# A change to a kernel

A Trainium2 kernel in raw Bass. Each change is traced through the code before it is run; then its result is given, and at the end why.

## The inputs

From the reference program:

~~~python
kernel_name = 'mk_early_fusion_d2_tok_img512_r4_0c64f0'
~~~

The reference program's inputs, by name, type and shape:

~~~text
x: float32 [64, 3, 176, 208]
txt: float32 [64, 128, 128]
L0_tok_W: float32 [128, 768]
L0_tok_b: float32 [128]
L0_tok_cls_token: float32 [1, 1, 128]
L0_tok_pos_emb: float32 [1, 144, 1]
L0_attn_Wq: float32 [128, 128]
L0_attn_bq: float32 [128]
L0_attn_Wk: float32 [128, 128]
L0_attn_bk: float32 [128]
L0_attn_Wv: float32 [128, 128]
L0_attn_bv: float32 [128]
L0_attn_Wo: float32 [128, 128]
L0_attn_bo: float32 [128]
L0_attn_gamma: float32 [128]
L0_attn_beta: float32 [128]
L0_ffn_Wr: float32 [8, 128]
L0_ffn_br: float32 [8]
L0_ffn_W1: float32 [8, 128, 256]
L0_ffn_b1: float32 [8, 256]
L0_ffn_W2: float32 [8, 256, 128]
L0_ffn_b2: float32 [8, 128]
L1_attn_Wq: float32 [128, 128]
L1_attn_Wk: float32 [128, 128]
L1_attn_Wv: float32 [128, 128]
L1_attn_Wg: float32 [128, 8]
L1_attn_Wo: float32 [128, 128]
L1_attn_bo: float32 [128]
L1_ffn_Wg: float32 [128, 16]
L1_ffn_bg: float32 [16]
L1_ffn_We: float32 [16, 128, 128]
L1_ffn_be: float32 [16, 128]
~~~

## The kernel

This version passes the check below. Parts that the changes do not touch are left out, as marked.

~~~python
import concourse.bass as bass
from concourse import mybir
from contextlib import ExitStack
B = 64
D = 128
PATCHES = 143
LX = PATCHES + 1
TXT = 128
L = LX + TXT
KC = 768 // 128
H = 8
DH = D // H
T = L // H
HALF = L // 2
E1 = 8
HID = 256
# ... lines 17 to 19 left out
FW = 3 * FK + D
RT = -(-L // 3)
TILES = ((0, 0), (1, RT), (2, L - RT))
KT = ((0, RT), (RT, RT), (2 * RT, L - 2 * RT))
SUB = 32
# ... lines 25 to 31 stand in the diff
BLOCKS = len(PAIRED) * DH
ROWS = BLOCKS + PARTS
VECS = ("tok_b", "cls", "bq", "bk", "bv", "bo", "gamma", "beta", "bo1") + tuple(f"b1_{i}" for i in range(2 * E1))
NV = len(VECS)
class Chain:
    def __init__(self, eng, s, per_round):
        self.eng, self.s, self.per_round, self.n, self.r = eng, s, per_round, 0, 0
    def start(self, r):
        self.n, self.r = 0, r
    def link(self, ins):
        self.n += 1
        ins.then_inc(self.s, 1)
        self.eng.wait_ge(self.s, self.r * self.per_round + self.n)
    def end(self):
# ... lines 46 to 51 stand in the diff
    ALU = mybir.AluOpType
# ... lines 53 to 55 left out
    with ctx:
        def sb(name, shape, dt=f32):
            return ctx.enter_context(nc.sbuf_tensor(name, shape, dt))
        def sem(name):
            return ctx.enter_context(nc.semaphore(name))
# ... lines 61 to 64 left out
        wr_s = sb("wr_s", [128, E1])
        br_s = sb("br_s", [128, E1])
        w1_s = sb("w1_s", [128, E1, HID])
        w2_s = sb("w2_s", [128, E1, 2, D])
        b2_s = sb("b2_s", [E1, D])
        wp_s = sb("wp_s", [128, 3 * D + H])
        ident_s = sb("ident_s", [128, 128])
        tri_s = sb("tri_s", [128, E1, E1])
        erow_s = sb("erow_s", [E1, E1, 128])
# ... lines 74 to 81 left out
        xb = sb("xb", [128, KC, PATCHES])
# ... lines 83 to 88 stand in the diff
        diag = sb("diag", [RT, 2, 3, RT])
# ... lines 90 to 102 left out
        den = sb("den", [128, L])
# ... lines 104 to 111 stand in the diff
        cmp1 = sb("cmp1", [RT, 3, E1, E1])
# ... lines 113 to 119 stand in the diff
        x3 = sb("x3", [128, L])
# ... lines 121 to 126 left out
        P = ctx.enter_context(nc.psum_tensor("P1", [128, 8, 512], f32))
# ... lines 128 to 131 left out
        consts_set = sem("consts_set")
# ... lines 133 to 138 stand in the diff
        k_mm = sem("k_mm")
        v_mm = sem("v_mm")
        q_out = sem("q_out")
        k_out = sem("k_out")
        v_out = sem("v_out")
# ... lines 144 to 158 left out
        ctx_out = sem("ctx_out")
# ... lines 160 to 165 stand in the diff
        z2_ready = sem("z2_ready")
        h1_ready = sem("h1_ready")
# ... lines 168 to 172 left out
        combT_ready = sem("combT_ready")
        up_mm = sem("up_mm")
        gelu_done = sem("gelu_done")
        bc_mm = sem("bc_mm")
        hs_ready = sem("hs_ready")
        down_mm = sem("down_mm")
        h2_ready = sem("h2_ready")
        h2_stored = sem("h2_stored")
        proj_mm = sem("proj_mm")
        proj_out = sem("proj_out")
        feat_ready = sem("feat_ready")
# ... lines 184 to 186 left out
        class Norm:
            def __init__(self, name, half):
# ... lines 189 to 196 left out
                self.bc_mm = sem(name + "_bc_mm")
                self.ready = sem(name + "_ready")
        ln1, lny, ln2, ln3 = Norm("ln1", 0), Norm("lny", 1), Norm("ln2", 1), Norm("ln3", 0)
        loads = [(tokw_s, tok_w), (vec_s, vecs), (wqkv_s, wqkv), (wo_s, wo), (wr_s, wr), (br_s, br), (w1_s, w1),
                 (w2_s, w2), (b2_s, b2), (wp_s, wp), (ident_s, ident), (tri_s, tri), (erow_s, expert_rows),
                 (pos_s, pos)]
# ... lines 203 to 229 stand in the diff
                                 qkvT[j * DH:(j + 1) * DH, 2, :].rearrange("d (h t) -> d h t", h=H)).then_inc(v_stored, 16)
                sp.wait_ge(parts_ready, b + 1)
                for j in range(H):
# ... lines 233 to 238 stand in the diff
                for a, dst in ((0, qs), (1, ks)):
                    for n, pair in enumerate(PAIRED):
# ... lines 241 to 283 stand in the diff
        @block.tensor
        def _(pe):
            mm = nc.tensor.matmul
            def mean(n, src):
                mm(P[:, 6, 0:L], mean_w[:, :], src, start=True, stop=True).then_inc(n.mean_mm, 1)
            def variance(n, b):
                pe.wait_ge(n.squared, b + 1)
                for t, s in TILES:
                    last = mm(P[0:RT, 7, t:t + 1], sq[:, n.half, s:s + RT], mean_w[:, 0:1], start=True, stop=True)
                last.then_inc(n.var_mm, 1)
            def spread(n, b):
                pe.wait_ge(n.diag_ready, b + 1)
                for t, s in TILES:
# ... lines 297 to 349 stand in the diff
                    mean(lny, y1[:, :])
                elif k == 3:
# ... lines 352 to 374 stand in the diff
                        last = mm(P[0:nk, a, t * HALF:(t + 1) * HALF], qs[0:BLOCKS, h, k0:k0 + nk],
# ... lines 376 to 386 left out
            def values(b, h):
                pe.wait_ge(probs, b * H + h + 1)
                if h:
                    pe.wait_ge(ctx_out, b * H + h)
                for t, (k0, nk) in enumerate(KT):
# ... lines 392 to 402 stand in the diff
                pe.wait_ge(hs_ready, b * E1 + e + 1)
                for k in range(2):
                    last = mm(P[:, 5, 0:L], w2_s[:, e, k, :], hs[:, e % 2, k, :],
                              start=False, stop=(e == E1 - 1 and k == 1))
                last.then_inc(down_mm, 1)
            def maxima(b, h):
# ... lines 409 to 411 left out
                for t, (k0, nk) in enumerate(KT):
                    last = mm(P[0:PARTS, 5, k0:k0 + nk], nparts[0:nk, h % 2, t, :], ident_h[0:nk, 0:nk],
                              start=True, stop=True)
# ... lines 415 to 427 stand in the diff
                                c = (h * 3 + t) * (DH + 1)
# ... lines 429 to 433 left out
                    for h in range(H):
                        if heads and h + 1 < H:
# ... lines 436 to 474 stand in the diff
        @block.scalar
        def _(act):
            A = nc.scalar.activation
            def squares(n, b):
                act.wait_ge(n.centred, b + 1)
                A(sq[:, n.half, :], xc[:, n.half, :], ACT.Square).then_inc(n.squared, 1)
# ... lines 481 to 497 stand in the diff
                act.wait_ge(proj_mm, b * 3 + t + 1)
                src = P[0:RT, 6 + t % 2, :]
                kq = src[:, 0:2 * D].rearrange("p (a h d) -> p a h d", a=2, h=H)
                A(relu[:, t, :, :, 0:DH], kq, ACT.Relu)
                A(relu[:, t, :, :, DH:PHI], kq, ACT.Relu, scale=-1.0)
# ... lines 503 to 520 stand in the diff
                    deviation(lny, b)
# ... lines 522 to 537 stand in the diff
                    act.wait_ge(ctx_stored, b * 16)
                A(ctxu[:, :, h * T:(h + 1) * T], P[0:DH + 1, 4, 0:L].rearrange("p (j t) -> p j t", j=H),
                  ACT.Copy).then_inc(ctx_out, 1)
            def row(b, h):
                act.wait_ge(max_tr, b * H + h + 1)
                A(qs[BLOCKS:ROWS, h, :], P[0:PARTS, 5, 0:L], ACT.Copy).then_inc(max_row, 1)
            def gelu(b, e):
                act.wait_ge(up_mm, b * E1 + e + 1)
                if e >= 2:
                    act.wait_ge(hs_ready, b * E1 + e - 1)
                for k in range(2):
                    A(gl[:, e % 2, k, :], P[:, 2 * (e % 2) + k, 0:L], ACT.Gelu,
# ... lines 550 to 564 stand in the diff
                            act.wait_ge(st_mm, i * H + h + 1)
# ... lines 566 to 589 stand in the diff
            V = nc.vector
            mid = Chain(dve, router_step, ROUTER_STEPS)
            mem = Chain(dve, feature_step, FEATURE_STEPS)
            tops = Chain(dve, max_step, MAX_STEPS * H)
            split = Chain(dve, part_step, PART_STEPS)
            def centre(n, src, b):
                dve.wait_ge(n.mean_mm, b + 1)
                V.tensor_tensor(xc[:, n.half, :], src, P[:, 6, 0:L], ALU.subtract).then_inc(n.centred, 1)
            def invert(n, b):
                dve.wait_ge(n.sd_ready, b + 1)
                V.reciprocal(rstd[:, n.half, :], sd[:, n.half, :]).then_inc(n.rstd_ready, 1)
# ... lines 601 to 604 left out
            def scaled(n, dst, b):
# ... lines 606 to 623 stand in the diff
                    if known(b, 1):
                        dve.wait_ge(parts_ready, b)
# ... lines 626 to 643 stand in the diff
                g = bta[:, :, :].unsqueeze(3)
                if k == 1:
                    mem.start(b)
                    dve.wait_ge(proj_out, (b + 1) * 3)
                    mem.link(V.tensor_tensor(prod[:, :, :, 0:1], r[:, :, :, 0:1], r[:, :, :, PHI - 1:PHI], ALU.mult))
                elif k in (2, 4):
                    q = slice((k // 2 - 1) * H, k // 2 * H)
                    mem.link(V.tensor_tensor(prod[:, :, q, 1:PHI], r[:, :, q, 1:PHI], r[:, :, q, 0:PHI - 1], ALU.mult))
                elif k in (5, 6):
                    q = slice((k - 5) * H, (k - 4) * H)
                    mem.link(V.tensor_reduce(fsum[:, :, q], prod[:, :, q, :], AX.X, ALU.add))
                elif k == 7:
                    mem.link(V.tensor_scalar(fsum[:, :, :], fsum[:, :, :], 1e-6, None, ALU.add))
                    mem.link(V.reciprocal(fsum[:, :, :], fsum[:, :, :]))
                    mem.link(V.tensor_scalar(bta[:, :, :], bta[:, :, :], 0.5, 0.5, ALU.mult, ALU.add))
                    if known(b, 1):
                        dve.wait_ge(feat_stored, b * 48)
                elif k == 8:
                    for a in range(2):
                        c = 2 * FK * a
                        f = V.tensor_tensor(feat[:, :, c:c + FK].rearrange("p t (h f) -> p t h f", h=H),
                                            prod[:, :, a * H:(a + 1) * H, :],
                                            fsum[:, :, a * H:(a + 1) * H].unsqueeze(3).to_broadcast([RT, 3, H, PHI]),
                                            ALU.mult)
                        mem.link(f)
                elif k == 9:
                    mem.link(V.tensor_tensor(feat[:, :, FK:2 * FK].rearrange("p t (h f) -> p t h f", h=H),
                                             feat[:, :, 0:FK].rearrange("p t (h f) -> p t h f", h=H),
                                             g.to_broadcast([RT, 3, H, PHI]), ALU.mult))
                elif k == 10:
# ... lines 674 to 684 stand in the diff
                    dve.wait_ge(wo_mm, b + 1)
                    V.scalar_tensor_tensor(y1[:, :], P[:, 6, 0:L], vec("bo"), xn1[:, p, :], ALU.add, ALU.add)\
                     .then_inc(y1_ready, 1)
                elif k == 2:
                    dve.wait_ge(y1_ready, b + 1)
                    centre(lny, y1[:, :], b)
                elif k == 4:
                    invert(lny, b)
                elif k == 5:
# ... lines 694 to 715 stand in the diff
                    mid.link(V.tensor_tensor(ex[:, :, :], ex[:, :, :], r8[:, :].unsqueeze(2).to_broadcast([RT, 3, E1]),
# ... lines 717 to 719 left out
                    mid.link(V.tensor_tensor(cmp1[:, :, :, :], other, mine, ALU.is_gt))
                    mid.link(V.tensor_tensor(cmp2[:, :, :, :], other, mine, ALU.is_equal))
# ... lines 722 to 728 left out
            def maximum(b, h):
# ... lines 730 to 737 left out
                tops.link(V.tensor_copy(part[0], nmx[:, :]))
                tops.link(V.tensor_tensor(nleft[:, :], nmx[:, :], part[0], ALU.subtract))
                tops.link(V.tensor_copy(part[1], nleft[:, :]))
                tops.link(V.tensor_tensor(part[2], nleft[:, :], part[1], ALU.subtract))
                if h == H - 1:
# ... lines 743 to 750 stand in the diff
                        V.tensor_copy(vaug[:, :, :, :], P[0:RT, 5, 0:H * 3 * (DH + 1)].rearrange(
                            "p (h t d) -> p h t d", h=H, t=3)).then_inc(vaug_ready, 1)
                    for h in range(H):
# ... lines 754 to 782 stand in the diff
            V.memset(ks[BLOCKS:ROWS, :, :], 1.0).then_inc(consts_set, 1)
# ... lines 784 to 788 left out
            V.tensor_scalar(pos_s[:, 1:LX], pos_s[:, 1:LX], vec("tok_b"), None, ALU.add).then_inc(pos_ready, 1)
            V.tensor_scalar(h0[:, :, 0:1], pos_s[:, 0:1].unsqueeze(1).to_broadcast([128, 2, 1]), vec("cls"), None,
# ... lines 791 to 797 stand in the diff
    f32 = mybir.dt.float32
    ALU = mybir.AluOpType
    ACT = mybir.ActivationFunctionType
    NSUB = -(-L // SUB)
    LAST = (L - SUB) // 2
    ctx = ExitStack()
    with ctx:
        def sb(name, shape, dt=f32):
            return ctx.enter_context(nc.sbuf_tensor(name, shape, dt))
        def sem(name):
            return ctx.enter_context(nc.semaphore(name))
# ... lines 809 to 823 left out
        P = ctx.enter_context(nc.psum_tensor("P2", [128, 8, 512], f32))
# ... lines 825 to 856 left out
        def _(sp):
            def at(b):
                return b if isinstance(b, int) else sp.snap(b)
            def sub(n, p0):
                quads = [at(p0 + 4 * c) for c in range(QUADS)]
                for c in range(QUADS):
                    if c >= 2 or known(n, 1):
                        sp.wait_ge(kqt_ready, n * PAIRS + 4 * (c - 1))
                    for k in range(2):
                        sp.dma_start(kin[B * k:B * k + B, c % 2, :, :],
                                     feat_v[k][:, bass.ds(quads[c], 4), 0:3 * FK]).then_inc(k_loaded[c % 2], 16)
                if known(n, 1):
                    sp.wait_ge(r2_ready, n * QUADS)
                for k in range(2):
                    sp.dma_start(vin[B * k:B * k + B, :, :],
                                 feat_v[k][:, bass.ds(quads[0], PAIRS), 3 * FK:FW]).then_inc(v_loaded, 16)
# ... lines 873 to 885 left out
        def _(pe):
            mm = nc.tensor.matmul
# ... lines 888 to 1006 left out
        def _(act):
            A = nc.scalar.activation
            def sub(n):
# ... lines 1010 to 1024 left out
                for i in range(0, 2 * NT, 2):
                    act.wait_ge(low_tr, n * 2 * NT + i + 1)
                    A(low[:, 4 * (i // 2):4 * (i // 2) + 4, 0:3:2, :],
                      P[:, 4 + i % 4, :].rearrange("p (t k s) -> p t k s", t=4, k=2)[:, :, :, 0:SUB],
                      ACT.Copy, scale=-1.0).then_inc(low_even, 1)
                for i in range(0, NT, 2):
                    act.wait_ge(inv_tr, n * NT + i + 1)
                    A(invT[:, :, 4 * i:4 * i + 4].rearrange("p q t -> p t q"),
                      P[:, 4 + i % 4, :].rearrange("p (t q) -> p t q", t=4), ACT.Copy).then_inc(invT_even, 1)
                def take_u1(c):
                    act.wait_ge(u1_mm, n * QUADS + c + 1)
                    A(u1[:, c % 2, :, :].rearrange("p a n -> p (a n)"), P[:, c % 2, :], ACT.Copy).then_inc(u1_ready, 1)
                def take_u2(c):
                    act.wait_ge(u2_mm, n * QUADS + c + 1)
                    A(u2[:, c % 2, :, :].rearrange("p a n -> p (a n)"), P[:, c % 2, :], ACT.Copy).then_inc(u2_ready, 1)
# ... lines 1040 to 1049 left out
        def _(dve):
            V = nc.vector
            chain = Chain(dve, solve_step, SOLVE_STEPS)
            def sub(n):
# ... lines 1054 to 1070 left out
                for s in range(SUB - 1):
# ... lines 1072 to 1075 left out
                    ins = V.tensor_tensor(inv[:, below, :, 0:s + 1], inv[:, below, :, 0:s + 1],
# ... lines 1077 to 1106 left out
def experts_out(nc, read_d, h2_d, vecs, wo1, wg, bg, we, be, ident, expert_numbers, out):
# ... lines 1108 to 1114 left out
    with ctx:
        def sb(name, shape, dt=f32):
            return ctx.enter_context(nc.sbuf_tensor(name, shape, dt))
        def sem(name):
            return ctx.enter_context(nc.semaphore(name))
# ... lines 1120 to 1131 left out
        h2 = sb("h2b", [128, GRP, L])
# ... lines 1133 to 1152 left out
        P = ctx.enter_context(nc.psum_tensor("P3", [128, 8, 512], f32))
# ... lines 1154 to 1187 left out
        def _(sp):
            def at(b):
                return b if isinstance(b, int) else sp.snap(b)
# ... lines 1191 to 1195 left out
            def load_h2(first):
                sp.dma_start(h2[:, :, :], h2_d[bass.ds(first, GRP)].rearrange("o p n -> p o n")).then_inc(h2_in, 16)
# ... lines 1198 to 1216 left out
        def _(pe):
            mm = nc.tensor.matmul
            def group(r):
# ... lines 1220 to 1226 left out
                for u in range(GRP):
                    pe.wait_ge(rf_ready, r * GRP + u + 1)
                    mm(P[:, 2 * u, 0:L], wo1_s[:, :], rf[:, u, :], start=True, stop=True).then_inc(wo1_mm, 1)
                for u in range(GRP):
                    pe.wait_ge(h3_ready, r * GRP + u + 1)
                    mm(P[:, 2 * u, 0:L], mean3[:, :], h3[:, u, :], start=True, stop=True).then_inc(mean_mm, 1)
# ... lines 1233 to 1247 left out
                mm(P[:, 3, 0:GRP], ones3[0:1, :], gate[:, :], start=True, stop=True).then_inc(gate_mm, 1)
                for u in range(GRP):
                    pe.wait_ge(wsel_ready, r * GRP + u + 1)
                    mm(P[:, 2 * u, 0:L], wsel[:, u, :], x4[:, u, :], start=True, stop=True).then_inc(y_mm, 1)
# ... lines 1252 to 1257 left out
        def _(act):
            A = nc.scalar.activation
            def group(r):
                for u in range(GRP):
                    act.wait_ge(read_tr, r * GRP + u + 1)
                    A(rf[:, u, :], P[:, 2 * u, 0:L], ACT.Copy).then_inc(rf_ready, 1)
                for u in range(GRP):
                    act.wait_ge(centred, r * GRP + u + 1)
                    A(sq[:, u, :], xc[:, u, :], ACT.Square).then_inc(squared, 1)
                for u in range(GRP):
                    act.wait_ge(var_mm, r * GRP + u + 1)
                    A(sd[:, u, :], P[0:RT, 2 * u + 1, 0:3], ACT.Sqrt, bias=eps3[0:RT, :]).then_inc(sd_ready, 1)
                act.wait_ge(sc_ready, r + 1)
                A(sc[:, :, :], sc[:, :, :], ACT.Exp).then_inc(sc_exp, 1)
                act.wait_ge(gate_mm, r + 1)
                A(gcol[:, :], P[:, 3, 0:GRP], ACT.Copy).then_inc(gcol_ready, 1)
                for u in range(GRP):
                    e = act.value_load(best[0:1, u:u + 1], min_val=0, max_val=E2 - 1)
                    act.wait_ge(gcol_ready, r + 1)
                    A(wsel[:, u, :], we_s[:, bass.ds(e * D, D)], ACT.Copy, scale=gcol[:, u:u + 1]).then_inc(wsel_ready, 1)
                    A(bsel[:, u:u + 1], be_s[:, bass.ds(e, 1)], ACT.Copy, scale=gcol[:, u:u + 1]).then_inc(bsel_ready, 1)
# ... lines 1279 to 1284 left out
        def _(dve):
            V = nc.vector
            chain = Chain(dve, gate_step, GATE_STEPS)
            def group(r):
# ... lines 1289 to 1298 left out
                for u in range(GRP):
                    dve.wait_ge(sd_ready, r * GRP + u + 1)
                    V.reciprocal(rstd[:, u, :], sd[:, u, :]).then_inc(rstd_ready, 1)
# ... lines 1302 to 1309 left out
                V.tensor_reduce(msum[:, :], x4[:, :, :], AX.X, ALU.add).then_inc(msum_ready, GRP)
# ... lines 1311 to 1337 left out
            V.memset(mean3[:, :], 1.0 / D).then_inc(consts3_set, 1)
# ... lines 1339 to 1400 left out
~~~

## The check

Each version is built for the chip and then run in the instruction-level simulator with its race detector on. The run must end, and the outputs must be finite and agree with the reference within bounds. A version can fail by a data race, a semaphore race, a deadlock, NaN or inf, wrong values, a read of memory that it has not written, or a refusal by the build. The simulator fills memory that was never written with NaN and refuses most reads of bytes that still belong to an earlier tile. The race detector takes semaphore waits and drains, with what follows from them, as order. Queue order serves between TensorE's matmuls and transposes, except in the row-tile case below; on another engine it does not order a compute instruction's write after an earlier compute instruction's read, whatever the distance. It also counts as data races, when nothing orders them, two engines on one PSUM bank and 32-partition quadrant, reads included; two matmuls from different row tiles of one tiling mode into one bank and quadrant; and two Pool instructions in which different Q7 cores both read or both write the same 16 partitions, the cores being counted from each operand's start partition. A wait on an engine's compute instruction covers its earlier compute instructions. Most reads of SBUF or PSUM bytes last written under another tensor's name are refused, padding included.

## Change 1, to the kernel above

~~~diff
--- before.py
+++ after.py
@@ -25,7 +25,7 @@
 PAIRS = 16
 QUADS = PAIRS // 4
 GRP = 4
-ROUTER_STEPS, FEATURE_STEPS, SOLVE_STEPS, GATE_STEPS = 11, 11, 2 * (SUB - 1), 10
+ROUTER_STEPS, FEATURE_STEPS, SOLVE_STEPS, GATE_STEPS = 10, 11, 2 * (SUB - 1), 10
 MAX_STEPS, PART_STEPS = 5, 3
 PARTS = 3
 PAIRED = ((0, 0), (0, 1), (0, 2), (1, 0), (1, 1), (2, 0))
@@ -46,6 +46,8 @@
         assert self.n == self.per_round, (self.n, self.per_round)
 def known(b, least):
     return not isinstance(b, int) or b >= least
+def there(b):
+    return not isinstance(b, int) or 0 <= b < B
 def images(nc, x, txt, tok_w, pos, vecs, wqkv, wo, wr, br, w1, w2, b2, wp, ident, tri, expert_rows, h2_d, feat_d):
     f32 = mybir.dt.float32
     bf16 = mybir.dt.bfloat16
@@ -83,6 +85,7 @@
         h0 = sb("h0", [128, 2, L])
         xn1 = sb("xn1", [128, 2, L])
         xc = sb("xc", [128, 2, L])
+        text = sb("text", [128, TXT])
         sq = sb("sq", [128, 2, L])
         sd = sb("sd", [RT, 2, 3])
         rstd = sb("rstd", [RT, 2, 3])
@@ -104,8 +107,8 @@
         y1 = sb("y1", [128, L])
         z1 = sb("z1", [128, L])
         z2 = sb("z2", [128, L])
-        h1 = sb("h1", [128, L])
-        x2 = sb("x2", [128, L])
+        h1 = sb("h1", [128, 2, L])
+        x2 = sb("x2", [128, 2, L])
         lg = sb("lg", [RT, 3, E1])
         ex = sb("ex", [RT, 3, E1])
         r8 = sb("r8", [RT, 3])
@@ -113,7 +116,7 @@
         cmp2 = sb("cmp2", [RT, 3, E1, E1])
         rank = sb("rank", [RT, 3, E1])
         comb = sb("comb", [RT, 3, E1])
-        combT = sb("combT", [E1, L])
+        combT = sb("combT", [E1, 2, L])
         gl = sb("gl", [128, 2, 2, L])
         hs = sb("hs", [128, 2, 2, L])
         h2 = sb("h2", [128, L])
@@ -133,6 +136,7 @@
         pos_ready = sem("pos_ready")
         x_in = sem("x_in")
         txt_in = sem("txt_in")
+        text_ready = sem("text_ready")
         tok_mm = sem("tok_mm")
         h0_ready = sem("h0_ready")
         q_mm = sem("q_mm")
@@ -160,6 +164,7 @@
         ctx_stored = sem("ctx_stored")
         cfm_in = sem("cfm_in")
         den_in = sem("den_in")
+        den_ready = sem("den_ready")
         cfm_ready = sem("cfm_ready")
         wo_mm = sem("wo_mm")
         y1_ready = sem("y1_ready")
@@ -203,27 +208,22 @@
         NSET = 8
         block = ctx.enter_context(nc.Block())
         def schedule(round_):
-            round_(0, 0, with_features=False, tail=False, experts=False, project=False)
-            round_(1, 1, with_features=False, project=False)
-            round_(2, 0, with_features=False)
-            round_(3, 1)
-            round_(4, 0)
+            for i in range(5):
+                round_(i, i % 2)
             with round_.eng.Fori(5, B - 2, 2) as i:
                 round_(i, 1)
                 round_(i + 1, 0)
-            round_(B - 1, 1, start=False)
-            round_(B, 0, heads=False, start=False)
-            round_(B + 1, 1, heads=False, start=False, tail=False, experts=False)
-            round_(B + 2, 0, heads=False, start=False, tail=False, experts=False, project=False)
+            for i in range(B - 1, B + 4):
+                round_(i, i % 2)
         @block.sync
         def _(sp):
             def at(b):
                 return b if isinstance(b, int) else sp.snap(b)
             def load_x(b):
                 sp.dma_start(xb[:, :, :], x[bass.ds(b, 1)].rearrange("o p c n -> p (o c) n")).then_inc(x_in, 16)
-            def load_txt(b, p):
-                sp.dma_start(h0[:, p, LX:L], txt[bass.ds(b, 1)].rearrange("o p n -> p (o n)")).then_inc(txt_in, 16)
-            def relayout(b):
+            def load_text(b):
+                sp.dma_start(text[:, :], txt[bass.ds(b, 1)].rearrange("o p n -> p (o n)")).then_inc(txt_in, 16)
+            def store_qkv(b):
                 sp.wait_ge(v_out, b + 1)
                 for j in range(H):
                     sp.dma_start(v_d[:, :, j * T:(j + 1) * T],
@@ -233,6 +233,7 @@
                     sp.dma_start(qk_d[:, :, :, :, j * T:(j + 1) * T].rearrange("d a c h t -> d (a c) h t"),
                                  parts[j * DH:(j + 1) * DH, :, :, :].rearrange("d a c (h t) -> d (a c) h t", h=H))\
                       .then_inc(qk_stored, 16)
+            def load_qkv(b):
                 sp.wait_ge(v_stored, (b + 1) * 16 * H)
                 sp.dma_start(vd[1:DH + 1, :, :], v_d).then_inc(v_in, 16)
                 sp.wait_ge(qk_stored, (b + 1) * 16 * H)
@@ -241,43 +242,40 @@
                         sp.dma_start(dst[n * DH:(n + 1) * DH, :, :], qk_d[:, a, pair[a], :, :]).then_inc(qk_in, 16)
             class Round:
                 eng = sp
-                def __call__(self, i, p, with_features=True, heads=True, tail=True, experts=True, start=True,
-                             project=True):
-                    ahead, behind, last = at(i + 1), at(i - 1), at(i - 3)
-                    if start:
+                def __call__(self, i, p):
+                    ahead, behind, last = at(i + 1), at(i - 2), at(i - 4)
+                    if there(i + 1):
                         sp.wait_ge(tok_mm, i + 1)
                         load_x(ahead)
-                    if start and known(i, 1):
-                        if tail:
-                            sp.wait_ge(h1_ready, i)
-                        load_txt(ahead, 1 - p)
-                    if heads:
-                        if tail and not start:
+                        sp.wait_ge(text_ready, i + 1)
+                        load_text(ahead)
+                        store_qkv(i + 1)
+                    if there(i):
+                        if there(i - 1):
                             sp.wait_ge(h1_ready, i)
                         sp.wait_ge(ctx_out, (i + 1) * H)
                         sp.dma_start(ctx_d.rearrange("j d n -> d j n"), ctxu[:, :, :]).then_inc(ctx_stored, 16)
+                        if there(i + 1):
+                            load_qkv(i + 1)
                         sp.wait_ge(ctx_stored, (i + 1) * 16)
                         sp.dma_start(cfm[:, :], ctx_d[:, 1:DH + 1, :]).then_inc(cfm_in, 16)
                         sp.dma_start(den[:, :], ctx_d[:, 0:1, :].to_broadcast([H, DH, L])).then_inc(den_in, 16)
-                    if start:
-                        relayout(i + 1)
-                    if with_features:
-                        sp.wait_ge(feat_ready, i - 2)
+                    if there(i - 4):
+                        sp.wait_ge(feat_ready, i - 3)
                         for t, s in TILES:
                             r = 2 * RT - s if t == 2 else 0
                             sp.dma_start(feat_d[bass.ds(last, 1), s + r:s + RT, :].rearrange("o p n -> (o p) n"),
                                          feat[r:RT, t, :]).then_inc(feat_stored, 16)
-                    if experts:
-                        sp.wait_ge(h2_ready, i)
+                    if there(i - 2):
+                        sp.wait_ge(h2_ready, i - 1)
                         sp.dma_start(h2_d[bass.ds(behind, 1)].rearrange("o p n -> p (o n)"), h2[:, :])\
                           .then_inc(h2_stored, 16)
             for dst, src in loads:
                 sp.dma_start(dst[:], src).then_inc(consts_in, 16)
             load_x(0)
-            load_txt(0, 0)
-            sp.wait_ge(txt_in, 16)
-            load_txt(1, 1)
-            relayout(0)
+            load_text(0)
+            store_qkv(0)
+            load_qkv(0)
             schedule(Round())
             sp.wait_ge(h2_stored, B * 16)
             sp.wait_ge(feat_stored, B * 48)
@@ -297,53 +295,33 @@
                     last = mm(P[:, 7, s:s + RT], ones_s[0:RT, :], diag[:, n.half, t, :], start=True, stop=True)
                 last.then_inc(n.bc_mm, 1)
             def begin(k, b, p):
-                if k == 0:
+                if k == 7:
                     pe.wait_ge(x_in, (b + 1) * 16)
                     for c in range(KC):
                         last = mm(P[:, 6, 0:PATCHES], tokw_s[:, c, :], xb[:, c, :], start=(c == 0), stop=(c == KC - 1))
                     last.then_inc(tok_mm, 1)
-                elif k == 1:
+                elif k == 8:
                     pe.wait_ge(h0_ready, b + 1)
-                    pe.wait_ge(txt_in, (b + 1) * 16)
+                    pe.wait_ge(text_ready, b + 1)
                     mean(ln1, h0[:, p, :])
-                elif k == 2:
+                elif k == 9:
                     variance(ln1, b)
-                elif k == 4:
+                elif k == 11:
                     spread(ln1, b)
-                elif k == 5:
+                elif k == 12:
                     pe.wait_ge(ln1.ready, b + 1)
                     mm(P[:, 6, 0:L], wqkv_s[:, 0, :], xn1[:, p, :], start=True, stop=True).then_inc(q_mm, 1)
                     mm(P[:, 7, 0:L], wqkv_s[:, 1, :], xn1[:, p, :], start=True, stop=True).then_inc(k_mm, 1)
-                elif k == 6:
+                elif k == 13:
                     pe.wait_ge(q_out, b + 1)
                     mm(P[:, 6, 0:L], wqkv_s[:, 2, :], xn1[:, p, :], start=True, stop=True).then_inc(v_mm, 1)
-            def finish(k, b, after_begin):
-                if k == 7:
-                    pe.wait_ge(h2_ready, b + 1)
-                    if after_begin:
-                        pe.wait_ge(v_out, b + 4)
-                    else:
-                        pe.wait_ge(proj_out, b * 3)
-                    mean(ln3, h2[:, :])
-                elif k == 8:
-                    if after_begin:
-                        pe.wait_ge(k_out, b + 4)
-                    variance(ln3, b)
-                elif k == 10:
-                    spread(ln3, b)
-                elif k == 11:
-                    pe.wait_ge(ln3.ready, b + 1)
-                    for t in range(2):
-                        mm(P[0:RT, 6 + t, 0:3 * D + H], x3[:, t * RT:(t + 1) * RT], wp_s[:, :],
-                           start=True, stop=True).then_inc(proj_mm, 1)
-                elif k == 12:
-                    pe.wait_ge(proj_out, b * 3 + 1)
-                    mm(P[0:RT, 6, 0:3 * D + H], x3[:, L - RT:L], wp_s[:, :], start=True, stop=True).then_inc(proj_mm, 1)
-            def middle(k, b):
+            def attend(k, b):
                 if k == 1:
                     pe.wait_ge(cfm_ready, b + 1)
-                    if known(b, 2):
-                        pe.wait_ge(proj_out, (b - 1) * 3)
+                    if known(b, 1):
+                        pe.wait_ge(combT_ready, b)
+                    if known(b, 3):
+                        pe.wait_ge(proj_out, (b - 2) * 3)
                     mm(P[:, 6, 0:L], wo_s[:, :], cfm[:, :], start=True, stop=True).then_inc(wo_mm, 1)
                 elif k == 2:
                     pe.wait_ge(y1_ready, b + 1)
@@ -352,23 +330,48 @@
                     variance(lny, b)
                 elif k == 5:
                     spread(lny, b)
-                elif k == 8:
+            def route(k, b, p, after_begin):
+                if k == 0:
                     pe.wait_ge(h1_ready, b + 1)
-                    mean(ln2, h1[:, :])
-                elif k == 9:
+                    if after_begin:
+                        pe.wait_ge(v_out, b + 3)
+                        pe.wait_ge(k_out, b + 3)
+                    mean(ln2, h1[:, p, :])
+                elif k == 1:
                     variance(ln2, b)
-                elif k == 11:
+                elif k == 3:
                     spread(ln2, b)
-                elif k == 12:
+                elif k == 4:
                     pe.wait_ge(ln2.ready, b + 1)
                     for t, s in TILES:
-                        last = mm(P[0:RT, 7, t * E1:(t + 1) * E1], x2[:, s:s + RT], wr_s[:, :], start=True, stop=True)
+                        last = mm(P[0:RT, 7, t * E1:(t + 1) * E1], x2[:, p, s:s + RT], wr_s[:, :],
+                                  start=True, stop=True)
                     last.then_inc(router_mm, 1)
-                elif k == 15:
+                elif k == 7:
                     pe.wait_ge(comb_ready, b + 1)
                     for t, s in TILES:
                         last = nc.tensor.transpose(P[0:E1, 6, s:s + RT], comb[:, t, :], ident_s[0:RT, 0:RT])
                     last.then_inc(comb_tr, 1)
+            def finish(k, b, after_route):
+                if k == 8:
+                    pe.wait_ge(h2_ready, b + 1)
+                    if after_route:
+                        pe.wait_ge(combT_ready, b + 3)
+                    elif known(b, 1):
+                        pe.wait_ge(proj_out, b * 3)
+                    mean(ln3, h2[:, :])
+                elif k == 9:
+                    variance(ln3, b)
+                elif k == 11:
+                    spread(ln3, b)
+                elif k == 12:
+                    pe.wait_ge(ln3.ready, b + 1)
+                    for t in range(2):
+                        mm(P[0:RT, 6 + t, 0:3 * D + H], x3[:, t * RT:(t + 1) * RT], wp_s[:, :],
+                           start=True, stop=True).then_inc(proj_mm, 1)
+                elif k == 13:
+                    pe.wait_ge(proj_out, b * 3 + 1)
+                    mm(P[0:RT, 6, 0:3 * D + H], x3[:, L - RT:L], wp_s[:, :], start=True, stop=True).then_inc(proj_mm, 1)
             def scores(b, h):
                 for a in range(2):
                     for t, (k0, nk) in enumerate(KT):
@@ -392,11 +395,11 @@
                     last = mm(P[0:DH + 1, 4, 0:L], vaug[0:nk, h, t, :], pT[0:nk, h % 2, t, :],
                               start=(t == 0), stop=(t == 2))
                 last.then_inc(pv_mm, 1)
-            def up(b, e):
+            def up(b, e, p):
                 if e >= 2:
                     pe.wait_ge(gelu_done, b * 2 * E1 + 2 * (e - 1))
                 for k in range(2):
-                    last = mm(P[:, 2 * (e % 2) + k, 0:L], w1_s[:, e, k * D:(k + 1) * D], x2[:, :],
+                    last = mm(P[:, 2 * (e % 2) + k, 0:L], w1_s[:, e, k * D:(k + 1) * D], x2[:, p, :],
                               start=True, stop=True)
                 last.then_inc(up_mm, 1)
             def down(b, e):
@@ -415,13 +418,13 @@
                 last.then_inc(max_tr, 1)
             class Round:
                 eng = pe
-                def __call__(self, i, p, with_features=True, heads=True, tail=True, experts=True, start=True,
-                             project=True):
+                def __call__(self, i, p):
+                    heads, experts = there(i), there(i - 2)
                     if heads:
                         pe.wait_ge(qk_in, (i + 1) * 16 * 2 * len(PAIRED))
                         pe.wait_ge(v_in, (i + 1) * 16)
-                        if known(i, 2):
-                            pe.wait_ge(h2_ready, i - 1)
+                        if known(i, 3):
+                            pe.wait_ge(h2_ready, i - 2)
                         scores(i, 0)
                         for h in range(H):
                             for t, (k0, nk) in enumerate(KT):
@@ -436,39 +439,43 @@
                             scores(i, h + 1)
                         if heads and h:
                             values(i, h - 1)
-                        if tail:
-                            middle(2 * h, i - 1)
+                        if there(i - 1):
+                            attend(2 * h, i - 1)
+                        if there(i + 1):
+                            begin(2 * h, i + 1, 1 - p)
                         if heads and h + 1 < H:
                             maxima(i, h + 1)
                         if heads:
                             shifted(i, h)
-                        if tail:
-                            middle(2 * h + 1, i - 1)
+                        if there(i - 1):
+                            attend(2 * h + 1, i - 1)
+                        if there(i + 1):
+                            begin(2 * h + 1, i + 1, 1 - p)
                     if heads:
                         values(i, H - 1)
                     if experts:
-                        up(i - 1, 0)
-                        pe.wait_ge(combT_ready, i)
+                        up(i - 2, 0, p)
+                        pe.wait_ge(combT_ready, i - 1)
                         if heads:
                             pe.wait_ge(ctx_out, (i + 1) * H)
-                        mm(P[:, 5, 0:L], b2_s[:, :], combT[:, :], start=True, stop=False)
+                        mm(P[:, 5, 0:L], b2_s[:, :], combT[:, p, :], start=True, stop=False)
                     for e in range(E1):
                         if experts:
                             if e + 1 < E1:
-                                up(i - 1, e + 1)
+                                up(i - 2, e + 1, p)
                             if e:
-                                down(i - 1, e - 1)
-                            mm(P[:, 4, 0:L], erow_s[:, e, :], combT[:, :], start=True, stop=True).then_inc(bc_mm, 1)
+                                down(i - 2, e - 1)
+                            mm(P[:, 4, 0:L], erow_s[:, e, :], combT[:, p, :], start=True, stop=True).then_inc(bc_mm, 1)
                         for k in (2 * e, 2 * e + 1):
-                            if start:
-                                begin(k, i + 1, 1 - p)
-                            if project:
-                                finish(k, i - 2, start)
+                            if there(i - 1):
+                                route(k, i - 1, 1 - p, there(i + 1))
+                            if there(i - 3):
+                                finish(k, i - 3, there(i - 1))
                     if experts:
-                        down(i - 1, E1 - 1)
+                        down(i - 2, E1 - 1)
             pe.wait_ge(consts_in, 16 * len(loads))
             pe.wait_ge(consts_set, NSET)
-            for k in range(7):
+            for k in range(7, 16):
                 begin(k, 0, 0)
             pe.wait_ge(v_out, 1)
             schedule(Round())
@@ -481,17 +488,22 @@
             def deviation(n, b):
                 act.wait_ge(n.var_mm, b + 1)
                 A(sd[:, n.half, :], P[0:RT, 7, 0:3], ACT.Sqrt, bias=eps_s[0:RT, :]).then_inc(n.sd_ready, 1)
-            def begin(k, b):
-                if k == 1:
+            def begin(k, b, p):
+                if k == 7:
+                    act.wait_ge(txt_in, (b + 1) * 16)
+                    if known(b, 2):
+                        act.wait_ge(h1_ready, b - 1)
+                    A(h0[:, p, LX:L], text[:, :], ACT.Copy).then_inc(text_ready, 1)
+                elif k == 8:
                     squares(ln1, b)
-                elif k == 2:
+                elif k == 9:
                     deviation(ln1, b)
-                elif k == 5:
+                elif k == 12:
                     act.wait_ge(q_mm, b + 1)
                     A(qkvT[:, 0, :], P[:, 6, 0:L], ACT.Identity, bias=vec("bq")).then_inc(q_out, 1)
                     act.wait_ge(k_mm, b + 1)
                     A(qkvT[:, 1, :], P[:, 7, 0:L], ACT.Identity, bias=vec("bk")).then_inc(k_out, 1)
-                elif k == 6:
+                elif k == 13:
                     act.wait_ge(v_mm, b + 1)
                     A(qkvT[:, 2, :], P[:, 6, 0:L], ACT.Identity, bias=vec("bv")).then_inc(v_out, 1)
             def take(b, t):
@@ -503,18 +515,18 @@
                 A(val[:, t, :, :], src[:, 2 * D:3 * D].rearrange("p (h d) -> p h d", h=H), ACT.Copy)
                 A(bta[:, t, :], src[:, 3 * D:3 * D + H], ACT.Tanh, scale=0.5).then_inc(proj_out, 1)
             def finish(k, b):
-                if k == 7:
+                if k == 8:
                     squares(ln3, b)
-                elif k == 8:
+                elif k == 9:
                     deviation(ln3, b)
-                elif k == 11:
+                elif k == 12:
                     if known(b, 1):
                         act.wait_ge(feat_ready, b)
                     take(b, 0)
                     take(b, 1)
-                elif k == 12:
+                elif k == 13:
                     take(b, 2)
-            def middle(k, b):
+            def attend(k, b):
                 if k == 2:
                     squares(lny, b)
                 elif k == 3:
@@ -522,16 +534,17 @@
                 elif k == 5:
                     act.wait_ge(lny.ready, b + 1)
                     A(z2[:, :], z1[:, :], ACT.Identity, bias=vec("beta"), scale=vec("gamma")).then_inc(z2_ready, 1)
-                elif k == 8:
+            def route(k, b, p):
+                if k == 0:
                     squares(ln2, b)
-                elif k == 9:
+                elif k == 1:
                     deviation(ln2, b)
-                elif k == 13:
+                elif k == 5:
                     act.wait_ge(lg_ready, b + 1)
                     A(ex[:, :, :], lg[:, :, :], ACT.Exp).then_inc(ex_ready, 1)
-                elif k == 15:
+                elif k == 7:
                     act.wait_ge(comb_tr, b + 1)
-                    A(combT[:, :], P[0:E1, 6, 0:L], ACT.Copy).then_inc(combT_ready, 1)
+                    A(combT[:, p, :], P[0:E1, 6, 0:L], ACT.Copy).then_inc(combT_ready, 1)
             def context(b, h):
                 act.wait_ge(pv_mm, b * H + h + 1)
                 if h == 0 and known(b, 1):
@@ -550,15 +563,17 @@
                       bias=vec(f"b1_{2 * e + k}")).then_inc(gelu_done, 1)
             class Round:
                 eng = act
-                def __call__(self, i, p, with_features=True, heads=True, tail=True, experts=True, start=True,
-                             project=True):
+                def __call__(self, i, p):
+                    heads, experts = there(i), there(i - 2)
                     if heads:
                         row(i, 0)
                     for h in range(H):
                         if heads and h:
                             context(i, h - 1)
-                        if tail:
-                            middle(2 * h, i - 1)
+                        if there(i - 1):
+                            attend(2 * h, i - 1)
+                        if there(i + 1):
+                            begin(2 * h, i + 1, 1 - p)
                         if heads and h + 1 < H:
                             row(i, h + 1)
                         if heads:
@@ -566,24 +581,26 @@
                             A(pT[:, h % 2, :, :].rearrange("p t (a c) -> p a t c", a=2),
                               P[0:RT, 2:4, 0:3 * HALF].rearrange("p a (t c) -> p a t c", t=3),
                               ACT.Exp, scale=DH ** -0.5).then_inc(probs, 1)
-                        if tail:
-                            middle(2 * h + 1, i - 1)
+                        if there(i - 1):
+                            attend(2 * h + 1, i - 1)
+                        if there(i + 1):
+                            begin(2 * h + 1, i + 1, 1 - p)
                     if heads:
                         context(i, H - 1)
                     if experts:
-                        gelu(i - 1, 0)
+                        gelu(i - 2, 0)
                     for e in range(E1):
                         if experts and e + 1 < E1:
-                            gelu(i - 1, e + 1)
+                            gelu(i - 2, e + 1)
                         for k in (2 * e, 2 * e + 1):
-                            if start:
-                                begin(k, i + 1)
-                            if project:
-                                finish(k, i - 2)
+                            if there(i - 1):
+                                route(k, i - 1, 1 - p)
+                            if there(i - 3):
+                                finish(k, i - 3)
             act.wait_ge(consts_in, 16 * len(loads))
             act.wait_ge(consts_set, NSET)
-            for k in range(7):
-                begin(k, 0)
+            for k in range(7, 16):
+                begin(k, 0, 0)
             schedule(Round())
         @block.vector
         def _(dve):
@@ -606,18 +623,20 @@
                 dve.wait_ge(n.bc_mm, b + 1)
                 V.tensor_tensor(dst, xc[:, n.half, :], P[:, 7, 0:L], ALU.mult).then_inc(n.ready, 1)
             def begin(k, b, p):
-                if k == 0:
+                if k == 7:
                     dve.wait_ge(tok_mm, b + 1)
+                    if known(b, 2):
+                        dve.wait_ge(h1_ready, b - 1)
                     V.tensor_tensor(h0[:, p, 1:LX], P[:, 6, 0:PATCHES], pos_s[:, 1:LX], ALU.add).then_inc(h0_ready, 1)
-                elif k == 1:
+                elif k == 8:
                     dve.wait_ge(h0_ready, b + 1)
-                    dve.wait_ge(txt_in, (b + 1) * 16)
+                    dve.wait_ge(text_ready, b + 1)
                     centre(ln1, h0[:, p, :], b)
-                elif k == 3:
+                elif k == 10:
                     invert(ln1, b)
-                elif k == 4:
+                elif k == 11:
                     scaled(ln1, xn1[:, p, :], b)
-                elif k == 7:
+                elif k == 14:
                     split.start(b)
                     dve.wait_ge(q_out, b + 1)
                     dve.wait_ge(k_out, b + 1)
@@ -626,18 +645,18 @@
                         dve.wait_ge(qk_stored, b * 16 * H)
                     split.link(V.tensor_copy(parts[:, :, 0, :], qkvT[:, 0:2, :]))
                     split.link(V.tensor_tensor(left[:, :, :], qkvT[:, 0:2, :], parts[:, :, 0, :], ALU.subtract))
-                elif k == 8:
+                elif k == 15:
                     split.link(V.tensor_copy(parts[:, :, 1, :], left[:, :, :]))
                     split.end()
                     V.tensor_tensor(parts[:, :, 2, :], left[:, :, :], parts[:, :, 1, :], ALU.subtract)\
                      .then_inc(parts_ready, 1)
             def finish(k, b):
-                if k == 7:
+                if k == 8:
                     dve.wait_ge(h2_ready, b + 1)
                     centre(ln3, h2[:, :], b)
-                elif k == 9:
+                elif k == 10:
                     invert(ln3, b)
-                elif k == 10:
+                elif k == 11:
                     scaled(ln3, x3[:, :], b)
             def features(k, b):
                 r = relu[:, :, :, :, :].rearrange("p t a h f -> p t (a h) f")
@@ -674,11 +693,11 @@
                     V.tensor_tensor(feat[:, :, 3 * FK:FW].rearrange("p t (h f) -> p t h f", h=H),
                                     val[:, :, :, :], g.to_broadcast([RT, 3, H, DH]), ALU.mult).then_inc(feat_ready, 1)
                     mem.end()
-            def middle(k, b, p):
+            def attend(k, b, p):
                 if k == 0:
-                    mid.start(b)
                     dve.wait_ge(den_in, (b + 1) * 16)
-                    mid.link(V.reciprocal(den[:, :], den[:, :]))
+                    V.reciprocal(den[:, :], den[:, :]).then_inc(den_ready, 1)
+                    dve.wait_ge(den_ready, b + 1)
                     dve.wait_ge(cfm_in, (b + 1) * 16)
                     V.tensor_tensor(cfm[:, :], cfm[:, :], den[:, :], ALU.mult).then_inc(cfm_ready, 1)
                 elif k == 1:
@@ -694,22 +713,26 @@
                     scaled(lny, z1[:, :], b)
                 elif k == 6:
                     dve.wait_ge(z2_ready, b + 1)
-                    V.tensor_tensor(h1[:, :], h0[:, p, :], z2[:, :], ALU.add).then_inc(h1_ready, 1)
-                elif k == 8:
+                    if known(b, 2):
+                        dve.wait_ge(h2_ready, b - 1)
+                    V.tensor_tensor(h1[:, p, :], h0[:, p, :], z2[:, :], ALU.add).then_inc(h1_ready, 1)
+            def route(k, b, p):
+                if k == 0:
+                    mid.start(b)
                     dve.wait_ge(h1_ready, b + 1)
-                    centre(ln2, h1[:, :], b)
-                elif k == 10:
+                    centre(ln2, h1[:, p, :], b)
+                elif k == 2:
                     invert(ln2, b)
-                elif k == 11:
-                    scaled(ln2, x2[:, :], b)
-                elif k == 12:
+                elif k == 3:
+                    scaled(ln2, x2[:, p, :], b)
+                elif k == 4:
                     dve.wait_ge(router_mm, b + 1)
                     mid.link(V.tensor_tensor(lg[:, :, :], P[0:RT, 7, 0:3 * E1].rearrange("p (t e) -> p t e", t=3),
                                              br_s[0:RT, :].unsqueeze(1).to_broadcast([RT, 3, E1]), ALU.add))
                     mid.link(V.tensor_reduce(r8[:, :], lg[:, :, :], AX.X, ALU.max))
                     V.tensor_tensor(lg[:, :, :], lg[:, :, :], r8[:, :].unsqueeze(2).to_broadcast([RT, 3, E1]),
                                     ALU.subtract).then_inc(lg_ready, 1)
-                elif k == 14:
+                elif k == 6:
                     dve.wait_ge(ex_ready, b + 1)
                     mid.link(V.tensor_reduce(r8[:, :], ex[:, :, :], AX.X, ALU.add))
                     mid.link(V.reciprocal(r8[:, :], r8[:, :]))
@@ -743,8 +766,8 @@
                     tops.end()
             class Round:
                 eng = dve
-                def __call__(self, i, p, with_features=True, heads=True, tail=True, experts=True, start=True,
-                             project=True):
+                def __call__(self, i, p):
+                    heads, experts = there(i), there(i - 2)
                     if heads:
                         maximum(i, 0)
                         dve.wait_ge(v_tr, i + 1)
@@ -754,29 +777,31 @@
                         if heads and h + 1 < H:
                             maximum(i, h + 1)
                         for k in (2 * h, 2 * h + 1):
-                            if tail:
-                                middle(k, i - 1, 1 - p)
+                            if there(i - 1):
+                                attend(k, i - 1, 1 - p)
+                            if there(i + 1):
+                                begin(k, i + 1, 1 - p)
                     for e in range(E1):
                         if experts:
-                            dve.wait_ge(gelu_done, (i - 1) * 2 * E1 + 2 * e + 2)
-                            dve.wait_ge(bc_mm, (i - 1) * E1 + e + 1)
+                            dve.wait_ge(gelu_done, (i - 2) * 2 * E1 + 2 * e + 2)
+                            dve.wait_ge(bc_mm, (i - 2) * E1 + e + 1)
                             if e >= 2:
-                                dve.wait_ge(down_mm, (i - 1) * E1 + e - 1)
+                                dve.wait_ge(down_mm, (i - 2) * E1 + e - 1)
                             V.tensor_tensor(hs[:, e % 2, :, :], gl[:, e % 2, :, :],
                                             P[:, 4, 0:L].unsqueeze(1).to_broadcast([128, 2, L]), ALU.mult)\
                              .then_inc(hs_ready, 1)
                         for k in (2 * e, 2 * e + 1):
-                            if start:
-                                begin(k, i + 1, 1 - p)
-                            if with_features:
-                                features(k, i - 3)
-                            if project:
-                                finish(k, i - 2)
+                            if there(i - 1):
+                                route(k, i - 1, 1 - p)
+                            if there(i - 4):
+                                features(k, i - 4)
+                            if there(i - 3):
+                                finish(k, i - 3)
                     if experts:
-                        dve.wait_ge(down_mm, i * E1)
-                        if known(i, 2):
-                            dve.wait_ge(h2_stored, (i - 1) * 16)
-                        V.tensor_tensor(h2[:, :], h1[:, :], P[:, 5, 0:L], ALU.add).then_inc(h2_ready, 1)
+                        dve.wait_ge(down_mm, (i - 1) * E1)
+                        if known(i, 3):
+                            dve.wait_ge(h2_stored, (i - 2) * 16)
+                        V.tensor_tensor(h2[:, :], h1[:, p, :], P[:, 5, 0:L], ALU.add).then_inc(h2_ready, 1)
             V.memset(mean_w[:, :], 1.0 / D).then_inc(consts_set, 1)
             V.memset(ones_s[:, :], 1.0).then_inc(consts_set, 1)
             V.memset(eps_s[:, :], 1e-5).then_inc(consts_set, 1)
@@ -791,7 +816,7 @@
                             ALU.add).then_inc(consts_set, 1)
             dve.wait_ge(pos_ready, 1)
             dve.wait_ge(consts_set, NSET)
-            for k in range(9):
+            for k in range(7, 16):
                 begin(k, 0, 0)
             schedule(Round())
 def memory(nc, feat_d, ident, eye_blocks, read_mask, read_d):
~~~

### Trace

1. The hunks, in order.
- ROUTER_STEPS goes from 11 to 10, and `there(b)` is added.
- A `text` buffer is new. `h1`, `x2` and `combT` gain two slots. `text_ready` and `den_ready` are new semaphores.
- `schedule` runs rounds 0..4, a Fori over 5..62, then 63..67, with gating by `there`.
- SP: the text load goes through `text`, the relayout is split into `store_qkv` and `load_qkv`, and stores shift by one round.
- PE: `begin` moves to k=7..13 inside the head loop for image i+1, `attend` handles image i-1, `route` handles i-1 in the expert loop, experts handle i-2, and `finish` handles i-3. Banks 6 and 7 are re-fenced.
- ACT and DVE get the same regrouping. `den` leaves the `mid` chain.

2. Do the loop bounds and slots hold? Fori from 5 to 62 by 2 gives i=5,7,..,61, so rounds 5..62 run, with parities 1 and 0. The largest `i + 1` image is 63, which is legal, and the smallest i-4 is 1. Static rounds 63..67 follow. Every stage's slot is its image's parity: `1 - p` for i-1 and i+1, `p` for i-2. The slots match.

3. Does the `mid` chain count agree? The reciprocal of `den` was one of the eleven links and now uses `den_ready` with its own wait `b + 1`, which leaves ten. `mid.start(b)` moved to route k=0, before the first remaining link. This agrees with 10.

4. Does `text` get written before its read, and is h0 free? `load_text(0)` precedes the rounds, and ACT at k=7 waits `txt_in` at `(b + 1) * 16`. SP reloads only after `text_ready` reaches i+1. Slot h0[:, 1-p] was last read by `attend(6, i-1)`. Both writers wait `h1_ready, b - 1`, which for b=i+1 is i, the count of image i-1. Closed by those waits.

5. Does splitting the relayout race on `v_d`, `qk_d` or `qkvT`? `store_qkv(i+1)` waits `v_out` i+2. That v matmul follows PE's `pe.wait_ge(v_in, (i + 1) * 16)` and the qk_in wait in round i, so the earlier reloads have landed. `load_qkv(i+1)` comes after `ctx_out` reaches (i+1)*H, so qs, ks and vd have been consumed. The DMA order rests on completion semaphores, which the Trainium skill's DMA page requires.

6. Banks 6 and 7, middle round i=10.
- attend(9) k=1 waits `combT_ready` 9 (route of image 8 in round 9) and `proj_out` (9-2)*3=21 (image 6, finished in round 9). Both counts are right.
- begin(11): tok into bank 6 follows the lny spread, whose diag depends on the centred data. Variance in bank 7 follows `h0_ready`, which DVE issues after `scaled(lny)`.
- route(9) waits v_out and k_out at 12, image 11. finish(7) waits combT_ready 10, image 9.
All closed.

7. First trips. Round 0 runs only heads(0) and begin(1), with v_out 1 waited beforehand. In round 1, attend(0) overwrites bank 6 after v_mm(1). PE has waited v_in for image 1, which SP issued after v_out 2. That also closes.

8. Can the interleaving deadlock? At h=6, PE issues begin(12) before maxima(7). ACT does begin(12) before row(7), and DVE reaches begin(12) after maximum(7), which needs scores(7), issued by PE at the start of h=6. begin(13) waits q_out, which ACT gives without needing anything later from PE. SP in round i needs results only from round i or earlier. No cycle appears.

9. h1, x2 and combT reuse. attend(i-1) k=6 waits h2_ready b-1 = i-2, covering image i-3, the slot's last final read. x2's old readers in PE precede the bc_mm waits of the previous round. combT's old readers precede comb_tr. These hold.

10. Bank 5 across rounds: what orders the bias matmul `mm(P[:, 5, 0:L], b2_s[:, :], combT[:, p, :], start=True, stop=False)` after DVE's read `V.tensor_tensor(h2[:, :], h1[:, p, :], P[:, 5, 0:L], ALU.add)` of the previous image? With heads, round i waits `h2_ready, i - 2` (known(i, 3)), and then ctx_out. For i=10 that is 8, images 0..7, and image 7 was read at the end of round 9. Closed for i up to 63.

11. Round 64: heads are false, so the h2_ready and ctx_out waits vanish. attend(63) remains, since there(63) holds. It waits `cfm_ready` 64, which DVE issues in round 64 after its round-63 h2 instruction. A wait on an engine's compute instruction covers its earlier compute instructions, so image 61's read is ordered before the image-62 bias matmul.

12. Round 65: there(65) and there(64) are false, so there are no heads, attend, begin or route. Experts run, since there(63) is true. PE ended round 64 with `down(62, 7)`, which waits hs_ready and increments `down_mm` to 63*8=504. Next on PE:
- `up(63, 0)`, with no wait because e < 2;
- `pe.wait_ge(combT_ready, 64)`, satisfied by ACT in round 64 at k=7, e=3;
- the b2 matmul into bank 5.
DVE at the end of round 64 waits `down_mm, (i - 1) * E1` = 504 and only then reads bank 5 for image 62.

13. Does any other wait stand between them? `down(62, 7)`'s hs_ready wait names a DVE instruction earlier than the h2 add. combT_ready 64 derives from comb_ready, which is also earlier on DVE. The h2_ready wait for image 62 is in `finish(8, 62)` at e=4 of round 65, after the bias matmul and several downs. Nothing printed orders the bias write after the read. Before the change the last expert round was 64, where tail was still on and supplied the order described in step 11. The extra round lost it.

14. The consequence: TensorE writes bank 5 on all quadrants while VectorE may be reading it. The Trainium skill's PSUM page says such simultaneous access by two engines to one bank and quadrant is a collision that software must guard. Besides the bank conflict, the same bytes are overwritten by a start matmul.

15. Other tail places: `up(63, 0)` in banks 0 and 1 follows gelu(62, 6), covered through hs_ready. Bank 4 is covered by hs_ready 7. finish(62) waits proj_out 186. These stay ordered.

16. Weighing: the remaining places examined closed. The bank 5 reuse at the start of round 65 lacks an order on every schedule, with PE ready to issue at once while DVE begins its read on the same down_mm. The forecast is a data race on PSUM bank 5, found before the values are compared.

Verdict before the run: it fails with a data race (chance of passing: 4 in 100).

### Result

The version failed with a data race.

~~~text
PsumBankConflict: PSUM bank conflict (core 0): DVE READ(P1) and the earlier PE WRITE(P1) both use PSUM bank 5, partitions 0-31, and nothing orders them: the earlier instruction is PE instruction #16326 and engine DVE is only synchronized with PE instructions through #16323.
Prior Instruction I-3402 :  PE Matmult wait:S[combT_ready]>=64 out=[dt.float32@P1_set+2560:[[4096, 128], [1, 272]]] in=[dt.float32@combT_set+272:[[544, 8], [1, 272]], dt.float32@b2_s_set:[[128, 8], [1, 128]]] start_tensor_calc=True stop_tensor_calc=False tile_size=(32, 128) tile_position=(0, 0) 
Current Instruction I-6829 : DVE TensorTensor wait:S[h2_stored]>=992 out=[dt.float32@h2_set:[[272, 128], [1, 272]]] in=[dt.float32@h1_set:[[544, 128], [1, 272]], dt.float32@P1_set+2560:[[4096, 128], [1, 272]]] op=AluOpType.add  update:S[h2_ready]++1
~~~

## Trying a fix

Steps 12 and 13 found it. The message's PE matmul, released by `combT_ready` 64, is image 63's bias write; its DVE add, waiting `h2_stored` 992 = 62 * 16, is image 62's read in round 64. Without heads, PE needs `h2_ready` 63 before that write.

~~~diff
--- before.py
+++ after.py
@@ -459,4 +459,6 @@
                         if heads:
                             pe.wait_ge(ctx_out, (i + 1) * H)
+                        else:
+                            pe.wait_ge(h2_ready, i - 2)
                         mm(P[:, 5, 0:L], b2_s[:, :], combT[:, p, :], start=True, stop=False)
                     for e in range(E1):
~~~

In round 65 the new wait asks for 63 completed adds, which include image 62's read of bank 5. That add needs `down_mm` 504 and `h2_stored` 992, both available without later PE work, so no cycle arises. In round 64 the wait for 62 is met by earlier adds. The remaining tail reuses of banks 4, 6 and 7 have their waits; a fault in the left-out lines is the main risk. Chance of passing: 92 in 100.

The patched version passed the check.

The run confirms that the added wait orders the bias matmul after the bank 5 read; the patched version was not run on a chip. It cures the fault in round 65. In round 64 the `else` also waits, for 62, where `cfm_ready` 64 already gave that order, so it is redundant there. It gives up no part of the change, only the unsafe overlap in round 65, and no other printed place needs mending.

## Why change 1 failed

The deciding rule, in the race detector and in the Trainium skill's PSUM page, is that two engines on one bank and quadrant need ordering. Rounds with heads have the `h2_ready` wait, and the headless round 64 has the `cfm_ready` wait of `attend(63)` (under `tail` before the change). Round 65, the expert round that the change adds, has neither. That page says a real collision raises an error and corrupts data, so a chip is exposed too; its timing was not run.

The trace in hindsight. The forecast was right, with the real cause. Steps 11 to 13 decided it, and they hold. DVE is synchronized with PE through #16323, likely the second matmul of `down(62, 7)`, and #16326 likely follows it after two `up` matmuls. Step 3 rests partly on left-out `mid` links, so it compares only the change of one; the patched version, which keeps these lines, bears it out. The trace named no second fault, and the run of the patched version showed none.

To carry over. When a software pipeline is deepened and its drain rounds are gated stage by stage, check for each drain round which stage supplied the wait that protects a reused PSUM bank or buffer, and whether that stage still runs there or another wait gives the same order.
